# A change to a kernel

A Trainium2 kernel in Tile for eight cores. Each change is traced through the code before it is run; then its result is given, and at the end why.

## The inputs

From the reference program:

~~~python
kernel_name = 'mk_macaron_d1_jaxref_r8_023bc1'
_drawn_inputs = setup_float32
def setup_float32(seed: int=0):
    np.random.seed(seed)
    _w = jnp.asarray
    def _L0_attn_setup():
        import jax, jax.numpy as jnp
        import numpy as np
        KEY_DIM = 16
        key = jax.random.key(0)
        k1, k2, k3, k4, k5 = jax.random.split(key, 5)
        B, N, D, H, KD, VD = (2, 256, 128, 16, 16, 64)
        return {'x': jax.random.normal(k1, (B, N, D), dtype=jnp.float32), 'query_proj': jax.random.normal(k2, (H, KD, D), dtype=jnp.float32) * 0.02, 'key_proj': jax.random.normal(k3, (H, KD, D), dtype=jnp.float32) * 0.02, 'value_proj': jax.random.normal(k4, (H, VD, D), dtype=jnp.float32) * 0.02, 'output_proj': jax.random.normal(k5, (D, H, VD), dtype=jnp.float32) * 0.02}
    _L0_attn_in = _L0_attn_setup()
    def _L0_ffn_setup():
        import jax, jax.numpy as jnp
        import numpy as np
        NS, L, H = (8, 256, 128)
        M, E, K = (512, 8, 2)
        EPS = 1e-09
        key = jax.random.key(0)
        ks = jax.random.split(key, 5)
        s = 0.02
        return {'x': jax.random.normal(ks[0], (NS, L, H), jnp.float32), 'Wr': jax.random.normal(ks[1], (H, E), jnp.float32) * s, 'br': jnp.zeros((E,), jnp.float32), 'W1': jax.random.normal(ks[2], (E, H, M), jnp.float32) * s, 'b1': jnp.zeros((E, M), jnp.float32), 'W2': jax.random.normal(ks[3], (E, M, H), jnp.float32) * s, 'b2': jnp.zeros((E, H), jnp.float32)}
    _L0_ffn_in = _L0_ffn_setup()
    _d = {'L0_attn_x': _L0_attn_in['x'], 'L0_attn_query_proj': _L0_attn_in['query_proj'], 'L0_attn_key_proj': _L0_attn_in['key_proj'], 'L0_attn_value_proj': _L0_attn_in['value_proj'], 'L0_attn_output_proj': _L0_attn_in['output_proj'], 'L0_ffn_Wr': _L0_ffn_in['Wr'], 'L0_ffn_br': _L0_ffn_in['br'], 'L0_ffn_W1': _L0_ffn_in['W1'], 'L0_ffn_b1': _L0_ffn_in['b1'], 'L0_ffn_W2': _L0_ffn_in['W2'], 'L0_ffn_b2': _L0_ffn_in['b2']}
    _x0 = _d['L0_attn_x']
    _d['L0_attn_x'] = jax.random.normal(jax.random.fold_in(jax.random.key(0), 1), (2, 1024, 128), dtype=_x0.dtype)
    del _x0
    return _d
def setup_float32(seed=0):
    import zlib
    import numpy as np
    out = dict(_drawn_inputs(seed))
    spreads = {'L0_ffn_br': (0.0, 0.1), 'L0_ffn_b1': (0.0, 0.469), 'L0_ffn_b2': (0.0, 0.1)}
    factors = {'L0_attn_query_proj': 8.0,
     'L0_attn_key_proj': 8.0,
     'L0_attn_value_proj': 8.0,
     'L0_attn_output_proj': 8.0}
    for name, (base, spread) in spreads.items():
        noise = np.random.default_rng([zlib.crc32(name.encode()), seed]).standard_normal(out[name].shape)
        drawn = base * np.exp(spread * noise) if base else spread * noise
        out[name] = jnp.asarray(drawn.astype(out[name].dtype))
    for name, factor in factors.items():
        out[name] = (out[name] * factor).astype(out[name].dtype)
    return out
def setup_inputs():
    return {k: jnp.asarray(v).astype(jnp.bfloat16) for k, v in setup_float32(0).items()}
~~~

## The kernel

This version passes the check below.

~~~python
from concourse import mybir
import concourse.bass as bass
from concourse.masks import make_identity
BF = mybir.dt.bfloat16
F32 = mybir.dt.float32
U32 = mybir.dt.uint32
AF = mybir.ActivationFunctionType
OP = mybir.AluOpType
AX = mybir.AxisListType
G = [list(range(8))]
E, H, M = 8, 128, 512
LN_EPS = 1e-5
EPS = 1e-9
def input_shard_spec():
    return {"L0_attn_x": ("core_a", ("core_b", "hbm"), None)}
def kernel(tc, ins, outs):
    nc = tc.nc
    V, A, P, T, S = nc.vector, nc.scalar, nc.gpsimd, nc.tensor, nc.sync
    out = outs[0]
    pools = []
    def sb(name, bufs=1):
        c = tc.sbuf_pool(name=name, bufs=bufs)
        pools.append(c)
        return c.__enter__()
    const = sb("const")
    wk = sb("wk", 2)
    ep = sb("ep", 6)
    def ct(shape, dt, name):
        return const.tile(shape, dt, name=name)
    pid_pe = nc.tensor.partition_id()
    pid_dv = nc.vector.partition_id()
    x_sb = ct([128, 2, 128], BF, "x_sb")
    wr_sb = ct([128, E], BF, "wr_sb")
    br_sb = ct([1, E], BF, "br_sb")
    b1_sb = ct([128, E, 4], BF, "b1_sb")
    b2_sb = ct([E, H], BF, "b2_sb")
    w1_sb = ct([128, E, M], BF, "w1_sb")
    w2_sb = ct([128, E, 4, H], BF, "w2_sb")
    qp_sb = ct([128, 2, 128], BF, "qp_sb")
    kp_sb = ct([128, 2, 128], BF, "kp_sb")
    vp_sb = ct([128, 8, 128], BF, "vp_sb")
    op_sb = ct([128, 1024], BF, "op_sb")
    S.dma_start(out=x_sb[:], in_=ins["L0_attn_x"][0].rearrange("(t p) d -> p t d", p=128))
    W1 = ins["L0_ffn_W1"].rearrange("e h m -> h e m")
    W2 = ins["L0_ffn_W2"].rearrange("e (p c) h -> p e (c h)", c=4)
    A.dma_start(out=wr_sb[:], in_=ins["L0_ffn_Wr"][:, :])
    S.dma_start(out=w1_sb[:, 0:2, :], in_=W1[:, 0:2, :])
    A.dma_start(out=b1_sb[:], in_=ins["L0_ffn_b1"].rearrange("e (p c) -> p e c", c=4))
    S.dma_start(out=w2_sb[:, 0:2], in_=W2[:, 0:2].rearrange("p e (c h) -> p e c h", c=4))
    S.dma_start(out=w1_sb[:, 2:8, :], in_=W1[:, 2:8, :])
    S.dma_start(out=w2_sb[:, 2:8], in_=W2[:, 2:8].rearrange("p e (c h) -> p e c h", c=4))
    P.dma_start(out=br_sb[:], in_=ins["L0_ffn_br"][:].unsqueeze(0))
    P.dma_start(out=b2_sb[:], in_=ins["L0_ffn_b2"][:, :])
    S.dma_start(out=qp_sb[:], in_=ins["L0_attn_query_proj"].rearrange("a b d -> (a b) d").rearrange("(t p) d -> p t d", p=128))
    S.dma_start(out=kp_sb[:], in_=ins["L0_attn_key_proj"].rearrange("a b d -> (a b) d").rearrange("(t p) d -> p t d", p=128))
    S.dma_start(out=vp_sb[:], in_=ins["L0_attn_value_proj"].rearrange("h v d -> (h v) d").rearrange("(t p) d -> p t d", p=128))
    S.dma_start(out=op_sb[:], in_=ins["L0_attn_output_proj"].rearrange("d h v -> d (h v)"))
    ident = ct([128, 128], BF, "ident")
    make_identity(nc, ident[:])
    ones_row = ct([1, 256], BF, "ones_row")
    V.memset(ones_row[:], 1.0)
    mhalf = ct([128, 2], F32, "mhalf")
    V.memset(mhalf[:], -0.5)
    e_base = ct([128, 2, 8], F32, "e_base")
    V.memset(e_base[:], 2.718281828459045)
    iota8 = ct([128, E], F32, "iota8")
    P.iota(iota8[:], pattern=[[1, E]], base=0, channel_multiplier=0, allow_small_or_imprecise_dtypes=True)
    b1f = ct([128, E, 4], F32, "b1f")
    sel = ct([128, 2, 1024], BF, "sel")
    V.memset(sel[:], 0.0)
    own = (pid_dv % 4) * 256
    for t in range(2):
        V.tensor_copy(sel[:, t, bass.ds(own + t * 128, 128)], ident[:])
    V.tensor_copy(b1f[:], b1_sb[:])
    def layernorm(xs, name):
        st = wk.tile([128, 2, 6], F32, name="st")
        mv = wk.tile([128, 2, 2], F32, name="mv")
        ve = wk.tile([128, 2], F32, name="ve")
        rs = wk.tile([128, 2], F32, name="rs")
        xn = wk.tile([128, 2, 128], BF, name="xn")
        for t in range(2):
            V.bn_stats(st[:, t, :], xs[t])
            V.bn_aggr(mv[:, t, :], st[:, t, :])
        V.tensor_scalar(ve[:], mv[:, :, 1], LN_EPS, None, OP.add)
        P.tensor_tensor(rs[:], ve[:], mhalf[:], OP.pow)
        for t in range(2):
            V.tensor_scalar(xn[:, t, :], xs[t], mv[:, t, 0:1], rs[:, t:t + 1], OP.subtract, OP.mult)
        tp = mpool.tile([128, 256], BF, name="tp")
        for t in range(2):
            T.transpose(tp[:, t * 128:(t + 1) * 128], xn[:, t, :], ident[:])
        xT = const.tile([128, 256], BF, name=name)
        V.tensor_copy(xT[:], tp[:])
        return xT
    def ffn(xT, acc):
        lg = mpool.tile([128, 2, E], F32, name="lg")
        for t in range(2):
            T.matmul(lg[:, t, :], xT[:, t * 128:(t + 1) * 128], wr_sb[:], start=True, stop=False)
            T.matmul(lg[:, t, :], ones_row[:, 0:128], br_sb[:], start=False, stop=True)
        lgs = wk.tile([128, 2, E], F32, name="lgs")
        V.tensor_copy(lgs[:], lg[:])
        srt = wk.tile([128, 2, E], F32, name="srt")
        idx = wk.tile([128, 2, E], U32, name="idx")
        dif = wk.tile([128, 2, E], F32, name="dif")
        ex = wk.tile([128, 2, E], F32, name="ex")
        sa = wk.tile([128, 2], F32, name="sa")
        s2 = wk.tile([128, 2], F32, name="s2")
        w12 = wk.tile([128, 2, 2], F32, name="w12")
        we = wk.tile([128, 2, E], F32, name="we")
        we1 = wk.tile([128, 2, E], F32, name="we1")
        for t in range(2):
            V.max(srt[:, t, :], lgs[:, t, :])
            V.max_index(idx[:, t, :], srt[:, t, :], lgs[:, t, :])
            V.tensor_scalar(dif[:, t, :], srt[:, t, :], srt[:, t, 0:1], None, OP.subtract)
        P.tensor_tensor(ex[:], e_base[:], dif[:], OP.pow)
        V.tensor_reduce(sa[:], ex[:], AX.X, OP.add)
        V.tensor_reduce(s2[:], ex[:, :, 0:2], AX.X, OP.add)
        V.scalar_tensor_tensor(s2[:], sa[:], EPS, s2[:], OP.mult, OP.add)
        V.reciprocal(s2[:], s2[:])
        for t in range(2):
            V.tensor_scalar(w12[:, t, :], ex[:, t, 0:2], s2[:, t:t + 1], None, OP.mult)
        V.tensor_reduce(sa[:], w12[:], AX.X, OP.add)
        V.tensor_scalar(sa[:], sa[:], EPS, 2.0, OP.add, OP.mult)
        V.reciprocal(sa[:], sa[:])
        for t in range(2):
            V.tensor_scalar(w12[:, t, :], w12[:, t, :], sa[:, t:t + 1], None, OP.mult)
            V.tensor_scalar(we1[:, t, :], iota8[:], idxf(idx, t, 1), w12[:, t, 1:2], OP.is_equal, OP.mult)
            V.tensor_scalar(we[:, t, :], iota8[:], idxf(idx, t, 0), w12[:, t, 0:1], OP.is_equal, OP.mult)
        V.tensor_tensor(we[:], we[:], we1[:], OP.add)
        for e in range(E):
            hp = hpool.tile([128, 4, 256], F32, name="hp")
            hT = wk.tile([128, 4, 256], BF, name="hT")
            for c in range(4):
                T.matmul(hp[:, c, :], w1_sb[:, e, c::4], xT[:], start=True, stop=True)
            for c in range(4):
                A.activation(hT[:, c, :], hp[:, c, :], AF.Gelu, bias=b1f[:, e, c:c + 1])
            yp = ypool.tile([128, 2, 128], F32, name="yp")
            for t in range(2):
                for c in range(4):
                    T.matmul(yp[:, t, :], hT[:, c, t * 128:(t + 1) * 128], w2_sb[:, e, c, :], start=(c == 0), stop=False)
                T.matmul(yp[:, t, :], ones_row[:, 0:128], b2row[:, e, :], start=False, stop=True)
            for t in range(2):
                V.scalar_tensor_tensor(acc[:, t, :], yp[:, t, :], we[:, t, e:e + 1], acc[:, t, :], OP.mult, OP.add)
    def idxf(idx, t, k):
        f = wk.tile([128, 1], F32, name=f"idxf{t}{k}")
        V.tensor_copy(f[:], idx[:, t, k:k + 1])
        return f[:]
    b2row = ct([1, E, H], BF, "b2row")
    P.dma_start(out=b2row[:], in_=ins["L0_ffn_b2"][:, :].unsqueeze(0))
    acc1 = ct([128, 2, 128], F32, "acc1")
    wq = ct([128, 4, 128], BF, "wq")
    wkk = ct([128, 4, 128], BF, "wkk")
    wvo = ct([128, 16, 128], BF, "wvo")
    with tc.psum_pool(name="mp", bufs=1) as mpool, tc.psum_pool(name="hp", bufs=2) as hpool, tc.psum_pool(name="yp", bufs=2) as ypool:
        V.tensor_copy(acc1[:], x_sb[:])
        xT1 = layernorm([x_sb[:, 0, :], x_sb[:, 1, :]], "xT1")
        ffn(xT1, acc1)
        V.memset(wq[:], 0.0)
        V.memset(wkk[:], 0.0)
        woT = wk.tile([128, 8, 128], BF, name="woT", bufs=1)
        for (src, dst, q) in ((qp_sb, wq, True), (kp_sb, wkk, False)):
            tp = mpool.tile([128, 256], BF, name="tp")
            for t in range(2):
                T.transpose(tp[:, t * 128:(t + 1) * 128], src[:, t, :], ident[:])
            dv = dst[:].rearrange("p g (hh k) -> p g hh k", k=32)[:, :, :, 0:16]
            if q:
                sv = tp[:].rearrange("p (k g hh) -> p g hh k", k=16, g=4)
            else:
                sv = tp[:].rearrange("p (g hh k) -> p g hh k", k=16, g=4)
            for g in range(4):
                V.tensor_copy(dv[:, g], sv[:, g])
        for j in range(4):
            tp = mpool.tile([128, 256], BF, name="tp")
            for i in range(2):
                T.transpose(tp[:, i * 128:(i + 1) * 128], op_sb[:, (2 * j + i) * 128:(2 * j + i + 1) * 128], ident[:])
            V.tensor_copy(woT[:, 2 * j:2 * j + 2, :], tp[:].rearrange("p (i d) -> p i d", i=2))
        for half in range(2):
            for j in range(4):
                wp = hpool.tile([128, 2, 128], F32, name="hp")
                for i in range(2):
                    hpair = j * 2 + i
                    T.matmul(wp[:, i, :], vp_sb[half * 64:half * 64 + 64, hpair, :], woT[half * 64:half * 64 + 64, hpair, :], start=True, stop=True)
                dst = wvo[:].rearrange("p (a two) d -> p a two d", two=2)[:, 2 * j:2 * j + 2, half, :]
                V.tensor_copy(dst, wp[:])
        xT2 = layernorm([acc1[:, 0, :], acc1[:, 1, :]], "xT2")
    x1b = ct([128, 2, 128], BF, "x1b")
    V.tensor_copy(x1b[:], acc1[:])
    allx = ct([128, 8, 256], BF, "allx")
    with tc.collective(replica_groups=G, shared_outs=[allx[:]], sems=1) as cc:
        (r,) = cc.sems
        n = cc.remote_dma_broadcast_einops(allx[:], xT2[:], remote_sem=r, repeat="R p f -> S p R f")
        cc.wait_inc(r, n, acquire=[allx[:]])
    kT = ct([128, 4, 256], BF, "kT")
    qT = ct([128, 4, 1024], BF, "qT")
    vv = ct([128, 2, 16, 128], BF, "vv")
    with tc.psum_pool(name="pp", bufs=4) as ppool:
        for g in range(4):
            kp = ppool.tile([128, 512], F32, name="kp")
            T.matmul(kp[:, 0:256], wkk[:, g, :], xT2[:], start=True, stop=True)
            V.tensor_copy(kT[:, g, :], kp[:, 0:256])
        for t in range(2):
            for j in range(4):
                vp = ppool.tile([128, 512], F32, name="kp")
                T.matmul(vp[:], xT2[:, t * 128:(t + 1) * 128], wvo[:, 4 * j:4 * j + 4, :].rearrange("p a d -> p (a d)"), start=True, stop=True)
                A.copy(vv[:, t, 4 * j:4 * j + 4, :].rearrange("p a d -> p (a d)"), vp[:])
        bslot = (pid_pe // 4) * 4
        for g in range(4):
            for j in range(2):
                qp = ppool.tile([128, 512], F32, name="kp")
                T.matmul(qp[:], wq[:, g, :], allx[:, bass.ds(bslot + 2 * j, 2), :].rearrange("p a f -> p (a f)"), start=True, stop=True)
                if j == 0:
                    V.tensor_copy(qT[:, g, j * 512:(j + 1) * 512], qp[:])
                else:
                    A.copy(qT[:, g, j * 512:(j + 1) * 512], qp[:])
    oT = ct([128, 1024], BF, "oT")
    with tc.psum_pool(name="op", bufs=1) as opool, tc.psum_pool(name="spp", bufs=3) as spool:
        acc = opool.tile([128, 1024], F32, name="acc")
        for t in range(2):
            for j in range(2):
                T.matmul(acc[:, j * 512:(j + 1) * 512], x1b[:, t, :], sel[:, t, j * 512:(j + 1) * 512], start=(t == 0), stop=False, skip_group_check=True)
        for h in range(16):
            g, hh = h // 4, h % 4
            for t in range(2):
                sp = spool.tile([128, 1024], F32, name="sp")
                for j in range(2):
                    T.matmul(sp[:, j * 512:(j + 1) * 512], kT[hh * 32:hh * 32 + 32, g, t * 128:(t + 1) * 128], qT[hh * 32:hh * 32 + 32, g, j * 512:(j + 1) * 512], start=True, stop=True, tile_position=(hh * 32, 0))
                mx = ep.tile([128, 1], F32, name="mx")
                nm = ep.tile([128, 1], F32, name="nm")
                zz = ep.tile([128, 1], F32, name="zz")
                rz = ep.tile([128, 1], F32, name="rz")
                V.tensor_reduce(mx[:], sp[:], AX.X, OP.max)
                V.tensor_scalar(nm[:], mx[:], -0.25, None, OP.mult)
                es = ep.tile([128, 1024], BF, name="es")
                A.activation(es[:], sp[:], AF.Exp, bias=nm[:], scale=0.25, accum_out=zz[:])
                V.reciprocal(rz[:], zz[:])
                vz = ep.tile([128, 128], BF, name="vz")
                P.tensor_scalar(vz[:], vv[:, t, h, :], rz[:], None, OP.mult)
                last = h == 15 and t == 1
                for j in range(2):
                    T.matmul(acc[:, j * 512:(j + 1) * 512], vz[:], es[:, j * 512:(j + 1) * 512], start=False, stop=last, skip_group_check=True)
        V.tensor_copy(oT[:, 0:512], acc[:, 0:512])
        A.copy(oT[:, 512:1024], acc[:, 512:1024])
    rx = ct([128, 8, 128], BF, "rx")
    with tc.collective(replica_groups=G, shared_outs=[rx[:]], sems=1) as cc:
        (r,) = cc.sems
        n = cc.remote_dma_broadcast_einops(rx[:], oT[:].rearrange("p (s f) -> p s f", s=8), remote_sem=r, rearrange="R p S f -> S p R f")
        cc.wait_inc(r, n, acquire=[rx[:]])
    acc2 = ct([128, 2, 128], F32, "acc2")
    y_sb = ct([128, 2, 128], BF, "y_sb")
    with tc.psum_pool(name="mp2", bufs=1) as mpool, tc.psum_pool(name="hp2", bufs=2) as hpool, tc.psum_pool(name="yp2", bufs=2) as ypool:
        x2p = ypool.tile([128, 2, 128], F32, name="yp")
        for b in range(2):
            for r4 in range(4):
                T.matmul(x2p[:, b, :], rx[:, b * 4 + r4, :], ident[:], start=(r4 == 0), stop=(r4 == 3))
        V.tensor_copy(acc2[:], x2p[:])
        xT3 = layernorm([acc2[:, 0, :], acc2[:, 1, :]], "xT3")
        ffn(xT3, acc2)
    V.tensor_copy(y_sb[:], acc2[:])
    ally = ct([128, 8, 2, 128], BF, "ally")
    with tc.collective(replica_groups=G, shared_outs=[ally[:]], sems=1) as cc:
        (r,) = cc.sems
        n = cc.remote_dma_broadcast_einops(ally[:].rearrange("p r b d -> p r (b d)"), y_sb[:].rearrange("p b d -> p (b d)"), remote_sem=r, repeat="R p f -> S p R f")
        cc.wait_inc(r, n, acquire=[ally[:]])
    for b in range(2):
        (S if b == 0 else A).dma_start(out=out[b].rearrange("(r p) d -> p r d", p=128), in_=ally[:, :, b, :])
    for c in reversed(pools):
        c.__exit__(None, None, None)
~~~

## The check

Each version is built for the chip and then run in the instruction-level simulator with its race detector on. The run must end, and the outputs must be finite and agree with the reference within bounds. A version can fail by a data race, a semaphore race, a deadlock, NaN or inf, wrong values, a read of memory that it has not written, or a refusal by the build. The simulator fills memory that was never written with NaN and refuses most reads of bytes that still belong to an earlier tile. Tile gives a tile its slot at its first write; tiles of one tag take their slots in the order in which the code first writes them, while other ready work may be reordered; a deadlock over slots is found when the kernel is built.

## Change 1, to the kernel above

~~~diff
--- before.py
+++ after.py
@@ -18,172 +18,207 @@
     V, A, P, T, S = nc.vector, nc.scalar, nc.gpsimd, nc.tensor, nc.sync
     out = outs[0]
     pools = []
-    def sb(name, bufs=1):
-        c = tc.sbuf_pool(name=name, bufs=bufs)
+    def pool(c):
         pools.append(c)
         return c.__enter__()
-    const = sb("const")
-    wk = sb("wk", 2)
-    ep = sb("ep", 6)
+    const = pool(tc.sbuf_pool(name="const", bufs=1))
+    wk = pool(tc.sbuf_pool(name="wk", bufs=2))
+    ep = pool(tc.sbuf_pool(name="ep", bufs=6))
+    bigp = pool(tc.psum_pool(name="bigp", bufs=3))
+    smp = pool(tc.psum_pool(name="smp", bufs=2))
     def ct(shape, dt, name):
         return const.tile(shape, dt, name=name)
-    pid_pe = nc.tensor.partition_id()
-    pid_dv = nc.vector.partition_id()
+    def big():
+        return bigp.tile([128, 1024], F32, name="big")
+    def sm(dt=F32):
+        return smp.tile([128, 512 if dt == F32 else 1024], dt, name="sm")
     x_sb = ct([128, 2, 128], BF, "x_sb")
     wr_sb = ct([128, E], BF, "wr_sb")
-    br_sb = ct([1, E], BF, "br_sb")
-    b1_sb = ct([128, E, 4], BF, "b1_sb")
-    b2_sb = ct([E, H], BF, "b2_sb")
+    wr_l = ct([128, E], BF, "wr_l")
+    br_b = ct([128, E], BF, "br_b")
+    b2_sb = ct([128, H], BF, "b2_sb")
     w1_sb = ct([128, E, M], BF, "w1_sb")
+    w1p = ct([128, E, M], BF, "w1p")
     w2_sb = ct([128, E, 4, H], BF, "w2_sb")
     qp_sb = ct([128, 2, 128], BF, "qp_sb")
     kp_sb = ct([128, 2, 128], BF, "kp_sb")
     vp_sb = ct([128, 8, 128], BF, "vp_sb")
     op_sb = ct([128, 1024], BF, "op_sb")
+    P.memset(b2_sb[:], 0.0)
     S.dma_start(out=x_sb[:], in_=ins["L0_attn_x"][0].rearrange("(t p) d -> p t d", p=128))
     W1 = ins["L0_ffn_W1"].rearrange("e h m -> h e m")
     W2 = ins["L0_ffn_W2"].rearrange("e (p c) h -> p e (c h)", c=4)
     A.dma_start(out=wr_sb[:], in_=ins["L0_ffn_Wr"][:, :])
-    S.dma_start(out=w1_sb[:, 0:2, :], in_=W1[:, 0:2, :])
-    A.dma_start(out=b1_sb[:], in_=ins["L0_ffn_b1"].rearrange("e (p c) -> p e c", c=4))
-    S.dma_start(out=w2_sb[:, 0:2], in_=W2[:, 0:2].rearrange("p e (c h) -> p e c h", c=4))
-    S.dma_start(out=w1_sb[:, 2:8, :], in_=W1[:, 2:8, :])
-    S.dma_start(out=w2_sb[:, 2:8], in_=W2[:, 2:8].rearrange("p e (c h) -> p e c h", c=4))
-    P.dma_start(out=br_sb[:], in_=ins["L0_ffn_br"][:].unsqueeze(0))
-    P.dma_start(out=b2_sb[:], in_=ins["L0_ffn_b2"][:, :])
+    A.dma_start(out=wr_l[:], in_=ins["L0_ffn_Wr"][127:128, :].to_broadcast([128, E]))
+    A.dma_start(out=w1p[127:128, :, :], in_=ins["L0_ffn_b1"][:, :].unsqueeze(0))
+    A.dma_start(out=br_b[:], in_=ins["L0_ffn_br"][:].unsqueeze(0).to_broadcast([128, E]))
+    for lo, hi in ((0, 2), (2, 5), (5, 8)):
+        S.dma_start(out=w1_sb[:, lo:hi, :], in_=W1[:, lo:hi, :])
+        S.dma_start(out=w2_sb[:, lo:hi], in_=W2[:, lo:hi].rearrange("p e (c h) -> p e c h", c=4))
+    P.dma_start(out=b2_sb[0:E, :], in_=ins["L0_ffn_b2"][:, :])
+    S.dma_start(out=op_sb[:], in_=ins["L0_attn_output_proj"].rearrange("d h v -> d (h v)"))
     S.dma_start(out=qp_sb[:], in_=ins["L0_attn_query_proj"].rearrange("a b d -> (a b) d").rearrange("(t p) d -> p t d", p=128))
     S.dma_start(out=kp_sb[:], in_=ins["L0_attn_key_proj"].rearrange("a b d -> (a b) d").rearrange("(t p) d -> p t d", p=128))
     S.dma_start(out=vp_sb[:], in_=ins["L0_attn_value_proj"].rearrange("h v d -> (h v) d").rearrange("(t p) d -> p t d", p=128))
-    S.dma_start(out=op_sb[:], in_=ins["L0_attn_output_proj"].rearrange("d h v -> d (h v)"))
     ident = ct([128, 128], BF, "ident")
     make_identity(nc, ident[:])
-    ones_row = ct([1, 256], BF, "ones_row")
-    V.memset(ones_row[:], 1.0)
-    mhalf = ct([128, 2], F32, "mhalf")
-    V.memset(mhalf[:], -0.5)
-    e_base = ct([128, 2, 8], F32, "e_base")
-    V.memset(e_base[:], 2.718281828459045)
+    pid_pe = nc.tensor.partition_id()
+    pid_dv = nc.vector.partition_id()
+    col127 = ct([128, 1], F32, "col127")
+    V.tensor_copy(col127[:], ident[:, 127:128])
+    pm = ct([128, 128], BF, "pm")
+    V.tensor_scalar(pm[:], ident[:], col127[:], None, OP.subtract)
     iota8 = ct([128, E], F32, "iota8")
     P.iota(iota8[:], pattern=[[1, E]], base=0, channel_multiplier=0, allow_small_or_imprecise_dtypes=True)
-    b1f = ct([128, E, 4], F32, "b1f")
+    xn1 = ct([128, 2, 128], BF, "xn1")
+    xn2 = ct([128, 2, 128], BF, "xn2")
+    V.memset(xn1[:, :, 127:128], 1.0)
+    wepad = ct([128, 2, 128], BF, "wepad")
+    P.memset(wepad[:], 0.0)
+    wq = ct([128, 4, 128], BF, "wq")
+    wkk = ct([128, 4, 128], BF, "wkk")
+    wvo = ct([128, 16, 128], BF, "wvo")
+    P.memset(wq[:], 0.0)
+    P.memset(wkk[:], 0.0)
     sel = ct([128, 2, 1024], BF, "sel")
-    V.memset(sel[:], 0.0)
+    P.memset(sel[:], 0.0)
+    wrh = ct([128, E], BF, "wrh")
+    wrd = ct([128, E], F32, "wrd")
+    wrl = ct([128, E], BF, "wrl")
+    def layernorm(xs, xn, width, xT):
+        st = wk.tile([128, 2, 6], F32, name="st")
+        mv = wk.tile([128, 2, 2], F32, name="mv")
+        rs = wk.tile([128, 2], F32, name="rs")
+        for t in range(2):
+            V.bn_stats(st[:, t, :], xs[t])
+            V.bn_aggr(mv[:, t, :], st[:, t, :])
+        P.tensor_scalar(rs[:], mv[:, :, 1], LN_EPS, -0.5, OP.add, OP.pow)
+        tp = sm(BF)
+        for t in range(2):
+            V.tensor_scalar(xn[:, t, 0:width], xs[t][:, 0:width], mv[:, t, 0:1], rs[:, t:t + 1], OP.subtract, OP.mult)
+            T.transpose(tp[:, t * 128:(t + 1) * 128], xn[:, t, :], ident[:])
+        V.tensor_copy(xT[:], tp[:, 0:256])
+    def router(xT, we):
+        lg = sm()
+        for t in range(2):
+            T.matmul(lg[:, t * E:(t + 1) * E], xT[:, t * 128:(t + 1) * 128], wrh[:], start=True, stop=False)
+            T.matmul(lg[:, t * E:(t + 1) * E], xT[:, t * 128:(t + 1) * 128], wrl[:], start=False, stop=True)
+        lgs = wk.tile([128, 2, E], F32, name="lgs")
+        V.tensor_tensor(lgs[:], lg[:, 0:2 * E].rearrange("p (t e) -> p t e", t=2), br_b[:].unsqueeze(1).to_broadcast([128, 2, E]), OP.add)
+        srt = wk.tile([128, 2, E], F32, name="srt")
+        idx = wk.tile([128, 2, E], U32, name="idx")
+        dif = wk.tile([128, 2, E], F32, name="dif")
+        th = wk.tile([128, 2, E], F32, name="th")
+        den = wk.tile([128, 2, E], F32, name="den")
+        ex = wk.tile([128, 2, E], F32, name="ex")
+        sa = wk.tile([128, 2], F32, name="sa")
+        t1 = wk.tile([128, 2], F32, name="t1")
+        idf = wk.tile([128, 2, 2], F32, name="idf")
+        oh = wk.tile([128, 2, 2, E], F32, name="oh")
+        f = wk.tile([128, 2, 2], F32, name="f")
+        for t in range(2):
+            V.max(srt[:, t, :], lgs[:, t, :])
+        V.tensor_tensor(dif[:], srt[:], srt[:, :, 0:1].to_broadcast([128, 2, E]), OP.subtract)
+        A.activation(th[:], dif[:], AF.Tanh, scale=0.5)
+        for t in range(2):
+            V.max_index(idx[:, t, :], srt[:, t, :], lgs[:, t, :])
+        V.tensor_copy(idf[:], idx[:, :, 0:2])
+        V.tensor_tensor(oh[:], iota8[:].unsqueeze(1).unsqueeze(1).to_broadcast([128, 2, 2, E]), idf[:].unsqueeze(3).to_broadcast([128, 2, 2, E]), OP.is_equal)
+        V.tensor_scalar(den[:], th[:], -1.0, 1.0, OP.mult, OP.add)
+        V.reciprocal(den[:], den[:])
+        V.scalar_tensor_tensor(ex[:], th[:], 1.0, den[:], OP.add, OP.mult)
+        V.tensor_reduce(sa[:], ex[:], AX.X, OP.add)
+        V.tensor_scalar(t1[:], ex[:, :, 1], 1.0, None, OP.add)
+        V.scalar_tensor_tensor(sa[:], sa[:], EPS, t1[:], OP.mult, OP.add)
+        V.scalar_tensor_tensor(sa[:], sa[:], EPS, t1[:], OP.mult, OP.add)
+        V.reciprocal(sa[:], sa[:])
+        V.tensor_scalar(f[:, :, 0], sa[:], 0.5, None, OP.mult)
+        V.scalar_tensor_tensor(f[:, :, 1], sa[:], 0.5, ex[:, :, 1], OP.mult, OP.mult)
+        V.tensor_tensor(oh[:], oh[:], f[:].unsqueeze(3).to_broadcast([128, 2, 2, E]), OP.mult)
+        V.tensor_tensor(we[:], oh[:, :, 0, :], oh[:, :, 1, :], OP.add)
+        V.tensor_copy(wepad[:, :, 0:E], we[:])
+    def ffn(xT, acc, prep):
+        we = wk.tile([128, 2, E], F32, name="we")
+        hps = {}
+        def up(e):
+            prep(e)
+            hp = big()
+            for c in range(4):
+                T.matmul(hp[:, c * 256:(c + 1) * 256], w1p[:, e, c::4], xT[:], start=True, stop=True)
+            hT = wk.tile([128, 4, 256], BF, name="hT", bufs=3)
+            A.activation(hT[:].rearrange("p c f -> p (c f)"), hp[:], AF.Gelu)
+            hps[e] = hT
+        up(0)
+        router(xT, we)
+        for e in range(E):
+            if e + 1 < E:
+                up(e + 1)
+            hT = hps[e]
+            yp = sm()
+            for t in range(2):
+                for c in range(4):
+                    T.matmul(yp[:, t * 128:(t + 1) * 128], hT[:, c, t * 128:(t + 1) * 128], w2_sb[:, e, c, :], start=(c == 0), stop=(c == 3))
+            for t in range(2):
+                V.scalar_tensor_tensor(acc[:, t, :], yp[:, t * 128:(t + 1) * 128], we[:, t, e:e + 1], acc[:, t, :], OP.mult, OP.add)
+            if e == 3:
+                tp = sm(BF)
+                for t in range(2):
+                    T.transpose(tp[:, t * 128:(t + 1) * 128], wepad[:, t, :], ident[:])
+                weT = wk.tile([128, 256], BF, name="weT")
+                V.tensor_copy(weT[:], tp[:, 0:256])
+                yb = sm()
+                for t in range(2):
+                    T.matmul(yb[:, t * 128:(t + 1) * 128], weT[:, t * 128:(t + 1) * 128], b2_sb[:], start=True, stop=True)
+                V.tensor_tensor(acc[:].rearrange("p t d -> p (t d)"), acc[:].rearrange("p t d -> p (t d)"), yb[:, 0:256], OP.add)
+    def prep1(e):
+        if e >= E:
+            return
+        wp = sm()
+        T.matmul(wp[:], pm[:], w1_sb[:, e, :], start=True, stop=True)
+        if e < 4:
+            A.copy(w1p[0:127, e, :], wp[0:127, :])
+        else:
+            V.tensor_copy(w1p[0:127, e, :], wp[0:127, :])
+    acc1 = ct([128, 2, 128], F32, "acc1")
+    xT1 = ct([128, 256], BF, "xT1")
+    layernorm([x_sb[:, 0, :], x_sb[:, 1, :]], xn1, 127, xT1)
+    V.tensor_tensor(wrd[:], wr_sb[:], wr_l[:], OP.subtract)
+    V.tensor_copy(wrh[:], wrd[:])
+    V.tensor_tensor(wrl[:], wrd[:], wrh[:], OP.subtract)
+    for e in range(4):
+        prep1(e)
+    P.tensor_copy(acc1[:], x_sb[:])
+    ffn(xT1, acc1, lambda e: prep1(e + 4) if e < 4 else None)
+    dexp = ct([128, 1], F32, "dexp")
+    A.activation(dexp[:], col127[:], AF.Exp)
+    woT = ct([128, 8, 128], BF, "woT")
+    for (src, dst, q) in ((qp_sb, wq, True), (kp_sb, wkk, False)):
+        tp = bigp.tile([128, 2048], BF, name="big")
+        for t in range(2):
+            T.transpose(tp[:, t * 128:(t + 1) * 128], src[:, t, :], ident[:])
+        dv = dst[:].rearrange("p g (hh k) -> p g hh k", k=32)[:, :, :, 0:16]
+        if q:
+            sv = tp[:, 0:256].rearrange("p (k g hh) -> p g hh k", k=16, g=4)
+        else:
+            sv = tp[:, 0:256].rearrange("p (g hh k) -> p g hh k", k=16, g=4)
+        for g in range(4):
+            A.copy(dv[:, g], sv[:, g])
+    tp = bigp.tile([128, 2048], BF, name="big")
+    for j in range(8):
+        T.transpose(tp[:, j * 128:(j + 1) * 128], op_sb[:, j * 128:(j + 1) * 128], ident[:])
+    A.copy(woT[:], tp[:, 0:1024].rearrange("p (i d) -> p i d", i=8))
+    for half in range(2):
+        wp = big()
+        for i in range(8):
+            T.matmul(wp[:, i * 128:(i + 1) * 128], vp_sb[half * 64:half * 64 + 64, i, :], woT[half * 64:half * 64 + 64, i, :], start=True, stop=True)
+        A.copy(wvo[:].rearrange("p (a two) d -> p a two d", two=2)[:, :, half, :], wp[:].rearrange("p (a d) -> p a d", a=8))
     own = (pid_dv % 4) * 256
     for t in range(2):
         V.tensor_copy(sel[:, t, bass.ds(own + t * 128, 128)], ident[:])
-    V.tensor_copy(b1f[:], b1_sb[:])
-    def layernorm(xs, name):
-        st = wk.tile([128, 2, 6], F32, name="st")
-        mv = wk.tile([128, 2, 2], F32, name="mv")
-        ve = wk.tile([128, 2], F32, name="ve")
-        rs = wk.tile([128, 2], F32, name="rs")
-        xn = wk.tile([128, 2, 128], BF, name="xn")
-        for t in range(2):
-            V.bn_stats(st[:, t, :], xs[t])
-            V.bn_aggr(mv[:, t, :], st[:, t, :])
-        V.tensor_scalar(ve[:], mv[:, :, 1], LN_EPS, None, OP.add)
-        P.tensor_tensor(rs[:], ve[:], mhalf[:], OP.pow)
-        for t in range(2):
-            V.tensor_scalar(xn[:, t, :], xs[t], mv[:, t, 0:1], rs[:, t:t + 1], OP.subtract, OP.mult)
-        tp = mpool.tile([128, 256], BF, name="tp")
-        for t in range(2):
-            T.transpose(tp[:, t * 128:(t + 1) * 128], xn[:, t, :], ident[:])
-        xT = const.tile([128, 256], BF, name=name)
-        V.tensor_copy(xT[:], tp[:])
-        return xT
-    def ffn(xT, acc):
-        lg = mpool.tile([128, 2, E], F32, name="lg")
-        for t in range(2):
-            T.matmul(lg[:, t, :], xT[:, t * 128:(t + 1) * 128], wr_sb[:], start=True, stop=False)
-            T.matmul(lg[:, t, :], ones_row[:, 0:128], br_sb[:], start=False, stop=True)
-        lgs = wk.tile([128, 2, E], F32, name="lgs")
-        V.tensor_copy(lgs[:], lg[:])
-        srt = wk.tile([128, 2, E], F32, name="srt")
-        idx = wk.tile([128, 2, E], U32, name="idx")
-        dif = wk.tile([128, 2, E], F32, name="dif")
-        ex = wk.tile([128, 2, E], F32, name="ex")
-        sa = wk.tile([128, 2], F32, name="sa")
-        s2 = wk.tile([128, 2], F32, name="s2")
-        w12 = wk.tile([128, 2, 2], F32, name="w12")
-        we = wk.tile([128, 2, E], F32, name="we")
-        we1 = wk.tile([128, 2, E], F32, name="we1")
-        for t in range(2):
-            V.max(srt[:, t, :], lgs[:, t, :])
-            V.max_index(idx[:, t, :], srt[:, t, :], lgs[:, t, :])
-            V.tensor_scalar(dif[:, t, :], srt[:, t, :], srt[:, t, 0:1], None, OP.subtract)
-        P.tensor_tensor(ex[:], e_base[:], dif[:], OP.pow)
-        V.tensor_reduce(sa[:], ex[:], AX.X, OP.add)
-        V.tensor_reduce(s2[:], ex[:, :, 0:2], AX.X, OP.add)
-        V.scalar_tensor_tensor(s2[:], sa[:], EPS, s2[:], OP.mult, OP.add)
-        V.reciprocal(s2[:], s2[:])
-        for t in range(2):
-            V.tensor_scalar(w12[:, t, :], ex[:, t, 0:2], s2[:, t:t + 1], None, OP.mult)
-        V.tensor_reduce(sa[:], w12[:], AX.X, OP.add)
-        V.tensor_scalar(sa[:], sa[:], EPS, 2.0, OP.add, OP.mult)
-        V.reciprocal(sa[:], sa[:])
-        for t in range(2):
-            V.tensor_scalar(w12[:, t, :], w12[:, t, :], sa[:, t:t + 1], None, OP.mult)
-            V.tensor_scalar(we1[:, t, :], iota8[:], idxf(idx, t, 1), w12[:, t, 1:2], OP.is_equal, OP.mult)
-            V.tensor_scalar(we[:, t, :], iota8[:], idxf(idx, t, 0), w12[:, t, 0:1], OP.is_equal, OP.mult)
-        V.tensor_tensor(we[:], we[:], we1[:], OP.add)
-        for e in range(E):
-            hp = hpool.tile([128, 4, 256], F32, name="hp")
-            hT = wk.tile([128, 4, 256], BF, name="hT")
-            for c in range(4):
-                T.matmul(hp[:, c, :], w1_sb[:, e, c::4], xT[:], start=True, stop=True)
-            for c in range(4):
-                A.activation(hT[:, c, :], hp[:, c, :], AF.Gelu, bias=b1f[:, e, c:c + 1])
-            yp = ypool.tile([128, 2, 128], F32, name="yp")
-            for t in range(2):
-                for c in range(4):
-                    T.matmul(yp[:, t, :], hT[:, c, t * 128:(t + 1) * 128], w2_sb[:, e, c, :], start=(c == 0), stop=False)
-                T.matmul(yp[:, t, :], ones_row[:, 0:128], b2row[:, e, :], start=False, stop=True)
-            for t in range(2):
-                V.scalar_tensor_tensor(acc[:, t, :], yp[:, t, :], we[:, t, e:e + 1], acc[:, t, :], OP.mult, OP.add)
-    def idxf(idx, t, k):
-        f = wk.tile([128, 1], F32, name=f"idxf{t}{k}")
-        V.tensor_copy(f[:], idx[:, t, k:k + 1])
-        return f[:]
-    b2row = ct([1, E, H], BF, "b2row")
-    P.dma_start(out=b2row[:], in_=ins["L0_ffn_b2"][:, :].unsqueeze(0))
-    acc1 = ct([128, 2, 128], F32, "acc1")
-    wq = ct([128, 4, 128], BF, "wq")
-    wkk = ct([128, 4, 128], BF, "wkk")
-    wvo = ct([128, 16, 128], BF, "wvo")
-    with tc.psum_pool(name="mp", bufs=1) as mpool, tc.psum_pool(name="hp", bufs=2) as hpool, tc.psum_pool(name="yp", bufs=2) as ypool:
-        V.tensor_copy(acc1[:], x_sb[:])
-        xT1 = layernorm([x_sb[:, 0, :], x_sb[:, 1, :]], "xT1")
-        ffn(xT1, acc1)
-        V.memset(wq[:], 0.0)
-        V.memset(wkk[:], 0.0)
-        woT = wk.tile([128, 8, 128], BF, name="woT", bufs=1)
-        for (src, dst, q) in ((qp_sb, wq, True), (kp_sb, wkk, False)):
-            tp = mpool.tile([128, 256], BF, name="tp")
-            for t in range(2):
-                T.transpose(tp[:, t * 128:(t + 1) * 128], src[:, t, :], ident[:])
-            dv = dst[:].rearrange("p g (hh k) -> p g hh k", k=32)[:, :, :, 0:16]
-            if q:
-                sv = tp[:].rearrange("p (k g hh) -> p g hh k", k=16, g=4)
-            else:
-                sv = tp[:].rearrange("p (g hh k) -> p g hh k", k=16, g=4)
-            for g in range(4):
-                V.tensor_copy(dv[:, g], sv[:, g])
-        for j in range(4):
-            tp = mpool.tile([128, 256], BF, name="tp")
-            for i in range(2):
-                T.transpose(tp[:, i * 128:(i + 1) * 128], op_sb[:, (2 * j + i) * 128:(2 * j + i + 1) * 128], ident[:])
-            V.tensor_copy(woT[:, 2 * j:2 * j + 2, :], tp[:].rearrange("p (i d) -> p i d", i=2))
-        for half in range(2):
-            for j in range(4):
-                wp = hpool.tile([128, 2, 128], F32, name="hp")
-                for i in range(2):
-                    hpair = j * 2 + i
-                    T.matmul(wp[:, i, :], vp_sb[half * 64:half * 64 + 64, hpair, :], woT[half * 64:half * 64 + 64, hpair, :], start=True, stop=True)
-                dst = wvo[:].rearrange("p (a two) d -> p a two d", two=2)[:, 2 * j:2 * j + 2, half, :]
-                V.tensor_copy(dst, wp[:])
-        xT2 = layernorm([acc1[:, 0, :], acc1[:, 1, :]], "xT2")
+    xT2 = ct([128, 256], BF, "xT2")
+    layernorm([acc1[:, 0, :], acc1[:, 1, :]], xn2, 128, xT2)
     x1b = ct([128, 2, 128], BF, "x1b")
-    V.tensor_copy(x1b[:], acc1[:])
+    P.tensor_copy(x1b[:], acc1[:])
     allx = ct([128, 8, 256], BF, "allx")
     with tc.collective(replica_groups=G, shared_outs=[allx[:]], sems=1) as cc:
         (r,) = cc.sems
@@ -192,75 +227,100 @@
     kT = ct([128, 4, 256], BF, "kT")
     qT = ct([128, 4, 1024], BF, "qT")
     vv = ct([128, 2, 16, 128], BF, "vv")
-    with tc.psum_pool(name="pp", bufs=4) as ppool:
-        for g in range(4):
-            kp = ppool.tile([128, 512], F32, name="kp")
-            T.matmul(kp[:, 0:256], wkk[:, g, :], xT2[:], start=True, stop=True)
-            V.tensor_copy(kT[:, g, :], kp[:, 0:256])
-        for t in range(2):
-            for j in range(4):
-                vp = ppool.tile([128, 512], F32, name="kp")
-                T.matmul(vp[:], xT2[:, t * 128:(t + 1) * 128], wvo[:, 4 * j:4 * j + 4, :].rearrange("p a d -> p (a d)"), start=True, stop=True)
-                A.copy(vv[:, t, 4 * j:4 * j + 4, :].rearrange("p a d -> p (a d)"), vp[:])
-        bslot = (pid_pe // 4) * 4
-        for g in range(4):
+    kp = big()
+    for g in range(4):
+        T.matmul(kp[:, g * 256:(g + 1) * 256], wkk[:, g, :], xT2[:], start=True, stop=True)
+    V.tensor_copy(kT[:].rearrange("p g f -> p (g f)"), kp[:])
+    for t in range(2):
+        for j in range(2):
+            vp = big()
+            for i in range(2):
+                T.matmul(vp[:, i * 512:(i + 1) * 512], xT2[:, t * 128:(t + 1) * 128], wvo[:, 8 * j + 4 * i:8 * j + 4 * i + 4, :].rearrange("p a d -> p (a d)"), start=True, stop=True)
+            if j == 0:
+                A.copy(vv[:, t, 0:8, :].rearrange("p a d -> p (a d)"), vp[:])
+            else:
+                V.tensor_copy(vv[:, t, 8:16, :].rearrange("p a d -> p (a d)"), vp[:])
+    acc = [sm(), sm()]
+    for t in range(2):
+        for j in range(2):
+            T.matmul(acc[j][:], x1b[:, t, :], sel[:, t, j * 512:(j + 1) * 512], start=(t == 0), stop=False, skip_group_check=True)
+    bslot = (pid_pe // 4) * 4
+    def qproj(g):
+        qp = big()
+        for j in range(2):
+            T.matmul(qp[:, j * 512:(j + 1) * 512], wq[:, g, :], allx[:, bass.ds(bslot + 2 * j, 2), :].rearrange("p a f -> p (a f)"), start=True, stop=True)
+        V.tensor_copy(qT[:, g, 0:512], qp[:, 0:512])
+        (A.copy if g == 0 else V.tensor_copy)(qT[:, g, 512:1024], qp[:, 512:1024])
+    oT = ct([128, 8, 128], BF, "oT")
+    zall = ct([128, 32], F32, "zall")
+    rall = ct([128, 32], F32, "rall")
+    groups = [(g, t) for g in range(4) for t in range(2)]
+    es_of = {}
+    def scores(k):
+        g, t = groups[k]
+        last = k == 7
+        for h2 in range(2):
+            sp = [big(), big()]
             for j in range(2):
-                qp = ppool.tile([128, 512], F32, name="kp")
-                T.matmul(qp[:], wq[:, g, :], allx[:, bass.ds(bslot + 2 * j, 2), :].rearrange("p a f -> p (a f)"), start=True, stop=True)
-                if j == 0:
-                    V.tensor_copy(qT[:, g, j * 512:(j + 1) * 512], qp[:])
+                for i in range(2):
+                    r0 = (h2 * 2 + i) * 32
+                    T.matmul(sp[i][:, j * 512:(j + 1) * 512], kT[r0:r0 + 32, g, t * 128:(t + 1) * 128], qT[r0:r0 + 32, g, j * 512:(j + 1) * 512], start=True, stop=True, tile_position=(r0, 0))
+            for i in range(2):
+                hh = h2 * 2 + i
+                z = zall[:, k * 4 + hh:k * 4 + hh + 1]
+                es = ep.tile([128, 1024], BF, name="es", bufs=10)
+                if last:
+                    A.activation(es[:], sp[i][:], AF.Exp, scale=0.25, accum_out=z)
                 else:
-                    A.copy(qT[:, g, j * 512:(j + 1) * 512], qp[:])
-    oT = ct([128, 1024], BF, "oT")
-    with tc.psum_pool(name="op", bufs=1) as opool, tc.psum_pool(name="spp", bufs=3) as spool:
-        acc = opool.tile([128, 1024], F32, name="acc")
-        for t in range(2):
+                    A.activation(es[:], sp[i][:], AF.Exp, scale=0.25)
+                    junk = ep.tile([128, 512], BF, name="junk", bufs=2)
+                    V.scalar_tensor_tensor(junk[:], es[:, 0:512], 1.0, es[:, 512:1024], OP.mult, OP.add, accum_out=z)
+                es_of[k, hh] = es
+    def av(k):
+        g, t = groups[k]
+        last = k == 7
+        step = 1 if last else 4
+        for h0 in range(0, 4, step):
+            V.reciprocal(rall[:, k * 4 + h0:k * 4 + h0 + step], zall[:, k * 4 + h0:k * 4 + h0 + step])
+        for hh in range(4):
+            vz = ep.tile([128, 128], BF, name="vz")
+            P.tensor_scalar(vz[:], vv[:, t, g * 4 + hh, :], rall[:, k * 4 + hh:k * 4 + hh + 1], 1.0, OP.mult, OP.mult)
             for j in range(2):
-                T.matmul(acc[:, j * 512:(j + 1) * 512], x1b[:, t, :], sel[:, t, j * 512:(j + 1) * 512], start=(t == 0), stop=False, skip_group_check=True)
-        for h in range(16):
-            g, hh = h // 4, h % 4
-            for t in range(2):
-                sp = spool.tile([128, 1024], F32, name="sp")
-                for j in range(2):
-                    T.matmul(sp[:, j * 512:(j + 1) * 512], kT[hh * 32:hh * 32 + 32, g, t * 128:(t + 1) * 128], qT[hh * 32:hh * 32 + 32, g, j * 512:(j + 1) * 512], start=True, stop=True, tile_position=(hh * 32, 0))
-                mx = ep.tile([128, 1], F32, name="mx")
-                nm = ep.tile([128, 1], F32, name="nm")
-                zz = ep.tile([128, 1], F32, name="zz")
-                rz = ep.tile([128, 1], F32, name="rz")
-                V.tensor_reduce(mx[:], sp[:], AX.X, OP.max)
-                V.tensor_scalar(nm[:], mx[:], -0.25, None, OP.mult)
-                es = ep.tile([128, 1024], BF, name="es")
-                A.activation(es[:], sp[:], AF.Exp, bias=nm[:], scale=0.25, accum_out=zz[:])
-                V.reciprocal(rz[:], zz[:])
-                vz = ep.tile([128, 128], BF, name="vz")
-                P.tensor_scalar(vz[:], vv[:, t, h, :], rz[:], None, OP.mult)
-                last = h == 15 and t == 1
-                for j in range(2):
-                    T.matmul(acc[:, j * 512:(j + 1) * 512], vz[:], es[:, j * 512:(j + 1) * 512], start=False, stop=last, skip_group_check=True)
-        V.tensor_copy(oT[:, 0:512], acc[:, 0:512])
-        A.copy(oT[:, 512:1024], acc[:, 512:1024])
+                T.matmul(acc[j][:], vz[:], es_of[k, hh][:, j * 512:(j + 1) * 512], start=False, stop=(last and hh == 3), skip_group_check=True)
+    qproj(0)
+    for k in range(8):
+        scores(k)
+        if k % 2 == 0 and k < 6:
+            qproj(k // 2 + 1)
+        if k > 0:
+            av(k - 1)
+    dgelu = ct([128, 1], F32, "dgelu")
+    A.activation(dgelu[:], rall[:, 31:32], AF.Gelu)
+    av(7)
+    V.tensor_copy(oT[:, :, 0:64], acc[0][:].rearrange("p (f s) -> p s f", s=8))
+    A.copy(oT[:, :, 64:128], acc[1][:].rearrange("p (f s) -> p s f", s=8))
     rx = ct([128, 8, 128], BF, "rx")
     with tc.collective(replica_groups=G, shared_outs=[rx[:]], sems=1) as cc:
         (r,) = cc.sems
-        n = cc.remote_dma_broadcast_einops(rx[:], oT[:].rearrange("p (s f) -> p s f", s=8), remote_sem=r, rearrange="R p S f -> S p R f")
+        n = cc.remote_dma_broadcast_einops(rx[:], oT[:], remote_sem=r, rearrange="R p S f -> S p R f")
         cc.wait_inc(r, n, acquire=[rx[:]])
     acc2 = ct([128, 2, 128], F32, "acc2")
     y_sb = ct([128, 2, 128], BF, "y_sb")
-    with tc.psum_pool(name="mp2", bufs=1) as mpool, tc.psum_pool(name="hp2", bufs=2) as hpool, tc.psum_pool(name="yp2", bufs=2) as ypool:
-        x2p = ypool.tile([128, 2, 128], F32, name="yp")
-        for b in range(2):
-            for r4 in range(4):
-                T.matmul(x2p[:, b, :], rx[:, b * 4 + r4, :], ident[:], start=(r4 == 0), stop=(r4 == 3))
-        V.tensor_copy(acc2[:], x2p[:])
-        xT3 = layernorm([acc2[:, 0, :], acc2[:, 1, :]], "xT3")
-        ffn(xT3, acc2)
+    x2p = sm()
+    for b in range(2):
+        for r4 in range(4):
+            T.matmul(x2p[:, b * 128:(b + 1) * 128], rx[:, b * 4 + r4, :], ident[:], start=(r4 == 0), stop=(r4 == 3))
+    V.tensor_copy(acc2[:], x2p[:, 0:256].rearrange("p (b d) -> p b d", b=2))
+    xT3 = ct([128, 256], BF, "xT3")
+    layernorm([acc2[:, 0, :], acc2[:, 1, :]], xn1, 127, xT3)
+    ffn(xT3, acc2, lambda e: None)
     V.tensor_copy(y_sb[:], acc2[:])
-    ally = ct([128, 8, 2, 128], BF, "ally")
+    ally = ct([128, 2, 8, 128], BF, "ally")
     with tc.collective(replica_groups=G, shared_outs=[ally[:]], sems=1) as cc:
         (r,) = cc.sems
-        n = cc.remote_dma_broadcast_einops(ally[:].rearrange("p r b d -> p r (b d)"), y_sb[:].rearrange("p b d -> p (b d)"), remote_sem=r, repeat="R p f -> S p R f")
+        n = cc.remote_dma_broadcast_einops(ally[:].rearrange("p b r d -> p r b d"), y_sb[:], remote_sem=r, repeat="R p b d -> S p R b d")
         cc.wait_inc(r, n, acquire=[ally[:]])
     for b in range(2):
-        (S if b == 0 else A).dma_start(out=out[b].rearrange("(r p) d -> p r d", p=128), in_=ally[:, :, b, :])
+        (S if b == 0 else A).dma_start(out=out[b].rearrange("(p r) d -> p r d", r=8), in_=ally[:, b, :, :])
     for c in reversed(pools):
         c.__exit__(None, None, None)
~~~

### Trace

1. Hunks in order.
- Pools: PSUM becomes `bigp` (3 slots of [128,1024] fp32) and `smp` (2 slots of 2 KiB).
- Loads: `wr_l`, `br_b`, the bias row in `w1p[127:128]`, padded `b2_sb`; `op_sb` moves earlier.
- Setup: `col127`, `pm`, `xn1` with a ones column, `wepad`, and memsets of `wq`, `wkk`, `sel`.
- LayerNorm: width parameter; pow in one `P.tensor_scalar`.
- Router: tanh form of exp, hi/lo `wrh`/`wrl`, one-hot `oh`.
- FFN: `up`/`prep` pipelining, bias inside the matmul, b2 at `e == 3`.
- Attention weights through `big` tiles; K, V and Q projections batched.
- Attention: no max subtraction, `zall`/`rall` columns, `es` with 10 slots, `scores`/`av` skewed by one, `dexp`, `dgelu`.
- Output: token order strided by 8 in `oT`, `ally` and `out`.

2. PSUM space. `bigp` is 3 × 4 KiB = 12 KiB, `smp` is 2 × 2 KiB = 4 KiB, total 16 KiB per partition, exactly the 8 banks. The bf16 shapes 2048 and 1024 are also 4 KiB and 2 KiB, so tags stay uniform. SBUF growth is mainly `w1p` (8 KiB) and the larger `es` pool (20 KiB); no total comes near the limit.

3. Can the `sm` slots deadlock? `acc = [sm(), sm()]` holds both through attention. Between it and the `oT` copies the new PSUM tiles are those of `qproj` and `scores`, both on `big()`. `x2p = sm()` comes after the copies. In `ffn`, each `wp`, `lg`, `yp`, `tp` and `yb` is drained by an instruction ahead of the second following `sm` in the code. Code order is therefore always an executable order.

4. `big` and `es` slots. In `scores`, two `sp` tiles live in three slots, and each is drained by its Exp. `scores(k)` writes 4 `es` while 4 from k−1 remain until `av(k - 1)`: 8 of 10. `hT` holds at most 2 of 3.

5. Does dropping feature 127 keep the FFN value? `pm[k,m] = I[k,m] - I[k,127]`, so `wp[m] = w1[m] - w1[127]` for m < 127. Normalised features sum to zero, hence x127 = −Σ of the others, and the identity holds. Row 127 of `xT1` is the 1.0 column of `xn1`, meeting b1 in `w1p[127:128]`. For the router, row 127 of `wrd` is wr minus itself, 0, and `br_b` is added afterwards. The new bf16 error is about 0.012 × 0.02, the size of the rounding already present in `xn`.

6. `w1p` writers. Upfront `prep1(0..3)`, then `up(0)` calls `prep1(4)`, up to `up(3)` calling `prep1(7)`. `up(4)` reads slice 4, written in `up(0)`. The second FFN writes nothing and reads complete slices. Engine writes start at partition 0 over 127 rows; only a DMA starts at 127.

7. Router algebra. (1+th)/(1−th) with th = tanh(d/2) is e^d. The old weight is ex/(2(t1 + EPS·s2)) with s2 = t1 + EPS·Σex. The two repeated `scalar_tensor_tensor` lines compute exactly s2 and then t1 + EPS·s2, so the repetition is no slip. `oh` has three free dims [2,2,8]; its product with `f` pairs k correctly.

8. b2: `wepad` columns 8..127 are zeroed, `b2_sb` rows 8..127 are zeroed ahead of the row load, and `weT` contracts over experts. The once-only add at `e == 3` equals the sum of weighted biases, including for `acc2`.

9. Accumulation bits. The Trainium skill's PSUM page says a `first_mm` matmul clears bits over its whole 2 KiB bank. `acc[0]` and `acc[1]` occupy separate banks, each with one `start=(t == 0)`, and no other start lands there. `lg` closes t=0 before starting t=1. In `scores`, consecutive row tiles write `sp[0]` and `sp[1]`, which are different banks.

10. Exp without max: q and k entries have spread about 1.8, so scaled scores have spread about 3.3. Even six spreads give e^20, finite in fp32 and bf16.

11. Token order. `oT[:, s, f]` takes column f·8+s: `acc[0]` gives f 0..63, `acc[1]` gives 64..127. Rank s then owns tokens p·8+s. The output uses `"(p r) d -> p r d", r=8` with `ally[:, b, r, :]`, row p·8+r. These agree. The residual enters through `sel` in natural order ahead of the permutation, which also agrees.

12. `zall` and `rall`, columns k·4+hh. k=0: `scores(0)` writes z columns 0..3. k=1: `scores(1)` writes 4..7, then `av(0)` writes r columns 0..3. k=4: `av(3)` writes r 12..15. k=7: `scores(7)` writes z 28..31 through `accum_out=z` on the Exp, then `av(6)` writes r 24..27. The loop ends with `rall` columns 28..31 unwritten.

13. The next lines are `A.activation(dgelu[:], rall[:, 31:32], AF.Gelu)` and then `av(7)`. Who writes `rall[:, 31]` before that read? `rall = ct([128, 32], F32, "rall")` has no memset. The only writer is `V.reciprocal(rall[:, k * 4 + h0:...])`, reaching column 31 only for k=7, h0=3, inside `av(7)`, after the activation.

14. Could reordering put the reciprocal first? Dependencies follow the traced order: the read precedes the write, so the later write waits on the read. The read of column 31 therefore always meets bytes nobody has written. It is a [128,1] read of a `const` tile with no earlier content. That `dgelu` is never consumed does not matter, as the read itself happens. By contrast `dexp` reads `col127`, written during setup.

15. Remaining place: the `ally` destination view [p, r, b, d] matches `y_sb` [p, b, d] repeated over R, and both strides stay within a partition.

16. Weighing: the arithmetic, slots and layout all close. One fault stands and is certain on every schedule: ScalarE's read of `rall[:, 31:32]` ahead of its sole writer. NaN in `dgelu` would be only its consequence and reaches no output. The forecast is a failure as a read of never-written memory.

Verdict before the run: it reads memory that it has not written, or goes out of bounds (chance of passing: 4 in 100).

### Result

The version was refused by the build.

~~~text
AssertionError: tensor_scalar on nc.gpsimd: op0=add and op1=pow must each be one of bypass, add, subtract, mult, max, min, is_equal, is_gt, is_ge, is_le, is_lt, the Pool engine's TENSOR_SCALAR op set (neuron-cc: NCC_IXCG966 "Instruction engine check failed (Pool)"; a bit-vector op pair is a Vector-engine-only form there, NCC_IBIR766). not_equal and the bit-vector ops run on nc.vector.tensor_scalar; divide, pow, mod and abs_max on neither engine's tensor_scalar
~~~

## Trying a fix

The message refuses a `tensor_scalar` on `nc.gpsimd` with op0=add and op1=pow. Only `P.tensor_scalar(rs[:], mv[:, :, 1], LN_EPS, -0.5, OP.add, OP.pow)` in `layernorm` pairs them. The change fused two instructions into it: the old add on `nc.vector`, and the Pool `tensor_tensor` pow that built before. The message puts pow on neither engine's `tensor_scalar`, so a move to `V` would not help. The repair can supply the exponent as a tensor again, `mhalf`, and the sum as `ve`. The other Pool `tensor_scalar`, for `vz`, uses mult twice, which is listed. The refusal also hid the fault of steps 13 and 14: `dgelu` reads `rall` column 31 before `av(7)` writes it. `zall` column 31, written by the last Exp, keeps the same place in the order.

~~~diff
--- before.py
+++ after.py
@@ -69,4 +69,6 @@
     pm = ct([128, 128], BF, "pm")
     V.tensor_scalar(pm[:], ident[:], col127[:], None, OP.subtract)
+    mhalf = ct([128, 2], F32, "mhalf")
+    V.memset(mhalf[:], -0.5)
     iota8 = ct([128, E], F32, "iota8")
     P.iota(iota8[:], pattern=[[1, E]], base=0, channel_multiplier=0, allow_small_or_imprecise_dtypes=True)
@@ -93,5 +95,7 @@
             V.bn_stats(st[:, t, :], xs[t])
             V.bn_aggr(mv[:, t, :], st[:, t, :])
-        P.tensor_scalar(rs[:], mv[:, :, 1], LN_EPS, -0.5, OP.add, OP.pow)
+        ve = wk.tile([128, 2], F32, name="ve")
+        V.tensor_scalar(ve[:], mv[:, :, 1], LN_EPS, None, OP.add)
+        P.tensor_tensor(rs[:], ve[:], mhalf[:], OP.pow)
         tp = sm(BF)
         for t in range(2):
@@ -296,5 +300,5 @@
             av(k - 1)
     dgelu = ct([128, 1], F32, "dgelu")
-    A.activation(dgelu[:], rall[:, 31:32], AF.Gelu)
+    A.activation(dgelu[:], zall[:, 31:32], AF.Gelu)
     av(7)
     V.tensor_copy(oT[:, :, 0:64], acc[0][:].rearrange("p (f s) -> p s f", s=8))
~~~

The add and the `tensor_tensor` pow are the forms that the passing kernel used, and `mhalf` and `ve` cost a few bytes per partition. `zall[:, 31:32]` is written by the Exp of k=7, hh=3 through `accum_out=z`, ahead of the `dgelu` read in code. The remaining risk is a further build refusal in the many new forms, such as the four-dimensional `oh` operands or the view of `ally`, or values outside the bounds from the Exp without a maximum. Chance of passing: 76 in 100.

The patched version was refused by the build.

~~~text
concourse._compat.FailWithoutRetryException: >3-D strided SBUF views are unsupported: after merging byte-dense free dims the operand must be at most 3-D (the DMA strides are already taken from the N-D view)
~~~

### A second try, on top of the first

The pow refusal is gone and another build refusal shows. It names no line. A strided SBUF view with more than three dimensions left after byte-dense merging, in a message that speaks of DMA strides, most likely means the last broadcast. `ally[:].rearrange("p b r d -> p r b d")` steps 128 elements over r, 1024 over b and 1 over d, so no two neighbours merge and four dimensions remain with p. The change swapped `ally` to [128, 2, 8, 128]. The broadcasts into `allx` and `rx` have three dimensions or fewer on each side. A repair can make b and d adjacent: `ally` as [128, 8, 2, 128], where they merge to 256. The strided token order lives in the `out` view and stays; only the slice of `ally` that it takes must follow.

~~~diff
--- before.py
+++ after.py
@@ -320,11 +320,11 @@
     ffn(xT3, acc2, lambda e: None)
     V.tensor_copy(y_sb[:], acc2[:])
-    ally = ct([128, 2, 8, 128], BF, "ally")
+    ally = ct([128, 8, 2, 128], BF, "ally")
     with tc.collective(replica_groups=G, shared_outs=[ally[:]], sems=1) as cc:
         (r,) = cc.sems
-        n = cc.remote_dma_broadcast_einops(ally[:].rearrange("p b r d -> p r b d"), y_sb[:], remote_sem=r, repeat="R p b d -> S p R b d")
+        n = cc.remote_dma_broadcast_einops(ally[:].rearrange("p r b d -> p r (b d)"), y_sb[:].rearrange("p b d -> p (b d)"), remote_sem=r, repeat="R p f -> S p R f")
         cc.wait_inc(r, n, acquire=[ally[:]])
     for b in range(2):
-        (S if b == 0 else A).dma_start(out=out[b].rearrange("(p r) d -> p r d", r=8), in_=ally[:, b, :, :])
+        (S if b == 0 else A).dma_start(out=out[b].rearrange("(p r) d -> p r d", r=8), in_=ally[:, :, b, :])
     for c in reversed(pools):
         c.__exit__(None, None, None)
~~~

The broadcast is again the call of the passing kernel, with 8 slots of 256 elements, and `ally` keeps its 4 KiB per partition. Row p·8+r of `out[b]` still takes rank r's value, so the order of step 11 holds. What remains is that the message may have meant another four-dimensional view, such as `iota8` broadcast for `oh`, and that the values have not been compared yet, with the Exp now taken without a maximum. Chance of passing: 80 in 100.

The patched version passed the check.

The run confirms that no refusal remains and that the values agree with the reference; the patched version was not run on a chip. The patch cures both refusals and the early read, though no run tested the `zall` hunk alone. It gives up the `[128, 2, 8, 128]` layout, so each output store again reads `ally` in runs of 128 elements. One broadcast per `b` into `ally[:, b]` might keep that layout.

## Why change 1 failed

Three rules decide the case. Per the first message, pow is legal on neither engine's `tensor_scalar`. The kernel before the change was protected by using it in `P.tensor_tensor`, with the exponent in a tile.

The second message allows a strided SBUF view at most three dimensions after its byte-dense free dimensions merge. The old `ally` kept b next to d, so that pair was one dimension. That the limit fell on this view was inferred, and the passing run bears it out: its patch touched only `ally`, its broadcast and its output slice.

The third is the check's own rule against reading memory never written. The old kernel had no `dgelu` read. No run shows how the simulator would have reported it: the build refused the only version that held the read, and both patched versions read `zall` instead.

On a chip. The build refuses this version, so no program exists and nothing reaches a chip.

The trace in hindsight. Step 1 listed "pow in one `P.tensor_scalar`", and no later step returned to it. Step 5 took up LayerNorm's features and skipped the instruction that makes `rs`. The printed code held the hint: the passing kernel spent two small tiles, `mhalf` and `ve`, and two instructions on this value, and used `OP.pow` only in `P.tensor_tensor`. The hint prompts a check but does not alone prove refusal.

Step 15 matched the letters of the `ally` view and found its strides inside a partition, which holds, but did not count the dimensions that remain after merging. The passing kernel had grouped them as `(b d)`.

Steps 12 to 14 found a further fault that the code supports: `rall[:, 31:32]` is read before `av(7)`, its only writer. The patched version reads `zall[:, 31:32]` instead. Step 16 was false in calling that the one fault, with everything else closed: two build refusals stood ahead of any simulated read. The verdict was therefore right that the version fails and wrong about how.

To carry over. When a change fuses two instructions into one `tensor_scalar` with two ops, check each op against the op set of that instruction on that engine. An op accepted by `tensor_tensor` on Pool, as pow is here, need not be accepted by `tensor_scalar`. When a change alters the SBUF view that a remote broadcast reads or writes, count the dimensions that are left once the adjacent dense ones have merged, the partition dimension included: more than three are refused.
